# A change to a kernel

A Trainium2 kernel in raw Bass. Each change is traced through the code before it is run; then its result is given, and at the end why.

## The inputs

From the reference program:

~~~python
kernel_name = 'mk_vit_tower_cls_d1_tok_img2048_r4_435e9f'
~~~

The reference program's inputs, by name, type and shape:

~~~text
x: float32 [8, 256, 64, 2]
cls_tok: float32 [1, 1, 512]
L0_tok_log_dt: float32 [256]
L0_tok_B_ri: float32 [256, 64, 2]
L0_tok_inv_A_real: float32 [256, 64]
L0_tok_A_imag: float32 [256, 64]
L0_attn_Wq: float32 [512, 512]
L0_attn_bq: float32 [512]
L0_attn_Wk: float32 [512, 512]
L0_attn_bk: float32 [512]
L0_attn_Wv: float32 [512, 512]
L0_attn_bv: float32 [512]
L0_attn_Wo: float32 [512, 512]
L0_attn_bo: float32 [512]
L0_attn_spiral_weight: float32 [16]
L0_attn_helix_rotation: float32 [512]
L0_ffn_router_w: float32 [512, 8]
L0_ffn_router_b: float32 [8]
L0_ffn_expert_w: float32 [8, 512, 512]
L0_ffn_expert_b: float32 [8, 512]
L0_ffn_out_w: float32 [512, 512]
L0_ffn_out_b: float32 [512]
~~~

## The kernel

This version passes the check below. Parts that the changes do not touch are left out, as marked.

~~~python
from contextlib import ExitStack
import concourse.bass as bass
from concourse import mybir
F32 = mybir.dt.float32
F32R = mybir.dt.float32r
ALU = mybir.AluOpType
ACT = mybir.ActivationFunctionType
AX_X = mybir.AxisListType.X
P = 128
BANK = 512
EPS = 1e-5
TWO_PI_HI = 6.28125
# ... lines 13 to 15 left out
def vit_tower_kernel(nc, x, cls_tok, log_dt, B_ri, inv_A_real, A_imag, Wq, bq, Wk, bk, Wv, bv, Wo, bo,
                     spiral, rot, router_w, router_b, expert_w, expert_b, out_w, out_b, out):
    NB, NH_SSM, NS, _ = x.shape
    D = Wq.shape[0]
    NHEAD = spiral.shape[0]
    DH = D // NHEAD
    NE = router_w.shape[1]
    KC = D // P
# ... lines 24 to 26 left out
    KEYS = BODY + 1
# ... lines 28 to 30 left out
    NBP = D // NA
# ... lines 32 to 37 left out
    TILES = NB * HALVES
# ... lines 39 to 42 left out
    SEL = 2
    NT = TILES + 1
    Y_RING = 4
    USED = -(-SEL * NB * KEYS // P)
    COLS = NT * SEL
# ... lines 48 to 57 stand in the diff
    FIRST_BANKS = (4, 5, 6, 7, 4, 5, 6, 7)
    UNITS = KC * HALVES
    assert S2 == P and NBP * NA == D and NB * NA == 64 and HALVES == 2 and DH == 32
    with ExitStack() as whole:
        def sb(scope, name, shape, dt=F32):
            return scope.enter_context(nc.sbuf_tensor(name, shape, dt))
        def sem(name):
            return whole.enter_context(nc.semaphore(name))
        ps = whole.enter_context(nc.psum_tensor("ps", [P, 8, BANK], F32))
        ident = sb(whole, "ident", [P, P])
        with ExitStack() as in_routing:
            of_place = sb(in_routing, "of_place", [P, COLS, P], F32R)
            of_tile = sb(in_routing, "of_tile", [P, COLS, 2, SLOTS], F32R)
            chosen = sb(in_routing, "chosen", [P, PAD + COLS, NE])
            cum_a = sb(in_routing, "cum_a", [P, PAD + COLS, NE])
            cum_b = sb(in_routing, "cum_b", [P, PAD + COLS, NE])
        with ExitStack() as to_end:
            ow_hi = sb(to_end, "ow_hi", [P, KC, D], F32R)
            with ExitStack() as as_loaded:
                ow = sb(as_loaded, "ow", [P, KC, D])
            ow_lo = sb(to_end, "ow_lo", [P, KC, D], F32R)
            y_rows = sb(to_end, "y_rows", [P, Y_RING, SEL, D])
        with ExitStack() as in_startup:
            zs = sb(in_startup, "zs", [P, NZ, HALVES, 2, NS])
            zt = sb(in_startup, "zt", [P, NZ, HALVES, 2, NS])
            sb(in_startup, "unused", [P, D])
            w_pow = sb(in_startup, "w_pow", [P, HALVES, 2, NA, 2, NS])
            mask = sb(in_startup, "mask", [P, KC, P])
        tok = sb(whole, "tok", [P, TILES + 1, D])
# ... lines 87 to 93 left out
        before = sb(whole, "before", [P, P])
# ... lines 95 to 158 left out
        slots = [ring[:, 0], ring[:, 1], r_low[:, :, :, :].rearrange("p (w m) s n -> p w m s n", w=2)]
# ... lines 160 to 174 left out
        v_sb = sb(at, "v_sb", [P, HALVES, D])
        with ExitStack() as in_first_batch:
            vblk_hi = sb(in_first_batch, "vblk_hi", [P, KC, P], F32R)
            vblk_lo = sb(in_first_batch, "vblk_lo", [P, KC, P], F32R)
            bo_row = sb(in_first_batch, "bo_row", [1, D])
# ... lines 180 to 196 left out
        late = ExitStack()
        prb = sb(late, "prb", [P, 2, HPC, KPAD])
        pts = sb(late, "pts", [P, NHEAD, HALVES, KPAD])
        h_ob = sb(late, "h_ob", [P, HALVES, D])
        ob = sb(late, "ob", [P, D])
        late.close()
        oc_hi, oc_lo = qblk_hi, qblk_lo
        attn.close()
# ... lines 205 to 215 stand in the diff
        rows = sb(ffn, "rows", [P, 4, D])
        ew_hi = sb(ffn, "ew_hi", [P, NE, KC, D], F32R)
        with ExitStack() as in_front:
            xnT = sb(in_front, "xnT", [P, 2, KC, BANK])
        with ExitStack() as in_routing:
# ... lines 221 to 226 stand in the diff
        token_of = sb(ffn, "token_of", [P, SLOTS], mybir.dt.uint32)
        expert_of = sb(ffn, "expert_of", [P, SLOTS], mybir.dt.int32)
        stc = sb(ffn, "stc", [P, 6])
        mvc = sb(ffn, "mvc", [P, 2])
        rsc = sb(ffn, "rsc", [P, 2, HALVES])
        logits = sb(ffn, "logits", [P, NT, NE])
        top8 = sb(ffn, "top8", [P, NT, 8])
        idx8 = sb(ffn, "idx8", [P, NT, 8], mybir.dt.uint32)
        idxf = sb(ffn, "idxf", [P, NT, SEL])
        spread = sb(ffn, "spread", [P, 3, NT])
        row_count = sb(ffn, "row_count", [P, NE])
        tiles_to = sb(ffn, "tiles_to", [P, 2, 4 + NE])
        first_slot = sb(ffn, "first_slot", [P, NE])
        slotf = sb(ffn, "slotf", [P, COLS])
        slot_tile = sb(ffn, "slot_tile", [P, COLS])
        slot_place = sb(ffn, "slot_place", [P, COLS])
        token_tile = sb(ffn, "token_tile", [P, SLOTS])
        tile_expert = sb(ffn, "tile_expert", [P, SLOTS])
# ... lines 245 to 251 stand in the diff
            "pool_angle_step": "a step of the angles' chain",
            "pool_angles": "angles, then the scales and biases of q and k",
            "pool_cls_rstd": "the class row's 1 / sqrt(variance + eps)",
            "pool_e_row": "the row that picks the output bias",
# ... lines 256 to 260 left out
            "pool_key_col": "four heads' probabilities of the class key, for a token tile",
# ... lines 262 to 265 left out
            "pool_out_bias": "a tile with the output bias added, to be kept for the end",
# ... lines 267 to 270 left out
            "act_cls_x": "high, then low part of the class row's column",
            "act_cls_value": "the class value's row, then high and low part of its column",
            "act_bias_high": "high part of v's bias, then its negative",
# ... lines 274 to 279 left out
            "act_tokens_kept": "token values of four channels, half of their rows",
            "act_xT_high": "high part of a turned tile",
            "act_qk_high": "high part of q or k of a chunk",
            "act_exp": "four heads' exponentials and their sums, for a token tile",
# ... lines 284 to 292 left out
            "act_slotT_high": "high part of a turned tile of slots",
            "act_gelu": "results of a tile of slots",
            "act_out_w_high": "high part of the output matrix",
# ... lines 296 to 301 left out
            "dve_r_upper": "two products of the table's upper half",
            "dve_l_product": "two products of coefficient and power, for a batch",
# ... lines 304 to 307 left out
            "dve_spread": "the class query spread over the heads, then the class rows' output",
            "dve_max": "two heads' maxima, for a token tile",
            "dve_recip": "four heads' reciprocal sums, for a token tile",
            "dve_normed": "four heads' probabilities, for a token tile",
# ... lines 312 to 317 left out
            "dve_attn_done": "the class rows after attention: all of it is done",
            "dve_stats2": "a step of the second norm's statistics",
            "dve_xn": "a token tile after the second norm",
            "dve_xnT_kept": "a turned token tile of odd number",
            "dve_route_step": "a step of the routing",
            "dve_logits": "logits of four tiles with the bias",
# ... lines 324 to 330 stand in the diff
            "dve_stores_used": "how many stores of slots hold a token's result",
            "dve_expert_low": "low part of an expert's matrix",
            "dve_slotT_low": "low part of a turned tile of slots",
            "dve_bias_added": "an expert's bias added",
            "dve_out_w_low": "low part of the output matrix",
            "dve_combined": "a step of gating and adding: two a tile",
# ... lines 337 to 340 left out
            "pe_cls_x": "the class row's column, then it less its high part",
            "pe_table_turned": "a bank of turned tables",
            "pe_tokens": "token values of four channels, half of their rows",
            "pe_x_turned": "a turned tile",
            "pe_qk": "q or k of a chunk",
            "pe_cls_value": "the class value's row, its column, then that less its high part",
            "pe_u": "the class value and biases through Wo",
            "pe_scores": "four heads' scores, for a token tile",
# ... lines 349 to 351 left out
            "pe_p_turned": "two heads' P^T of a token tile",
# ... lines 353 to 355 left out
            "pe_cls_projected": "the class rows through Wo",
            "pe_xn_turned": "a turned token tile",
            "pe_logitsT": "logits of four tiles, experts on partitions",
            "pe_logits": "a tile's logits",
            "pe_ranks": "entries in earlier rows, and in all rows",
            "pe_token_of": "tile and place of every slot's token",
            "pe_slot_turned": "a turned tile of slots",
            "pe_expert": "a tile of slots through its expert",
# ... lines 364 to 375 left out
            "loaded_cls": "the class token",
            "loaded_cls_row": "the class token, for its norm",
            "loaded_tokens0": "the first batch's tokens",
            "loaded_near": "the tokens of the rest of the first channels",
            "loaded_far": "the tokens of the other channels",
# ... lines 381 to 387 stand in the diff
        }
        s = {name: sem(name) for name in signals}
        st_h = [sem(f"stored_h{i}") for i in range(2)]
# ... lines 391 to 399 stand in the diff
        xn_dram = nc.dram_tensor("xn_dram", [NT * P, D], F32).ap()
        y_slots = nc.dram_tensor("y_slots", [(SLOTS + SEL) * P, D], F32).ap()
        def store_rows(engine, n, q):
            first, at = (n // 2 - 2) * GROUP * NA, q * 32 + n % 2 * HB
# ... lines 404 to 410 stand in the diff
            with engine.Fori(1, LOOPED) as pair:
                step(2 * pair, 0, False)
                step(2 * pair + 1, 1, False)
            step(NT - 1, 0, False)
# ... lines 415 to 417 left out
        def _(sp):
            whole.enter_context(nc.allow_non_contiguous_dma(reason="a few hundred words of parameters"))
            sp.dma_start(cls_in[0:NB, :], cls_tok[0, :, :].broadcast_to([NB, D])).then_inc(s["loaded_cls_row"], 16)
# ... lines 421 to 438 left out
            for i in range(USED, SLOTS):
                sp.dma_start(y_slots[i * P:(i + 1) * P, :], u_sb[:, :]).then_inc(ld_ew[NE - 1], 16)
# ... lines 441 to 456 left out
            for n in range(4):
                sp.wait_ge(s["act_tokens_kept"], n + 1)
                sp.dma_start(tok0_dram[:, n * HB:(n + 1) * HB, :], so[:, n % 2, :].rearrange("r (h b) -> r h b", h=HB)
                             ).then_inc(s_row[n % 2], 16)
# ... lines 461 to 478 left out
            sp.dma_start(tok[0:NB, CLS, :], cls_tok[0, :, :].broadcast_to([NB, D])).then_inc(s["loaded_cls"], 16)
            def load_expert(e):
                sp.dma_start(ew[:, e, :, :], expert_w[e].rearrange("(k p) d -> p k d", p=P)
                             ).then_inc(ld_ew[e], 16)
            def keep_h(m, st):
                sp.wait_ge(s["pool_out_bias"], 2 * m + st + 1)
                sp.dma_start(h_dram[st * NB + m], h_ob[:, st, :]).then_inc(st_h[st], 16)
            def keep_xn(m, st):
                sp.wait_ge(s["dve_xn"], 2 * m + st + 1)
                t = st * NB + m
                sp.dma_start(xn_dram[t * P:(t + 1) * P, :], tok[:, t, :]).then_inc(s["stored_xn"], 16)
# ... lines 490 to 512 left out
            sp.wait_ge(s["pool_out_bias"], NT)
            sp.dma_start(h_dram[CLS], h_ob[:, 0, :]).then_inc(st_h[0], 16)
            sp.wait_ge(s["dve_xn"], NT)
            sp.dma_start(xn_dram[CLS * P:, :], tok[:, CLS, :]).then_inc(s["stored_xn"], 16)
            sp.wait_ge(s["pe_logits"], NT)
            sp.wait_ge(st_h[0], 16 * (NB + 2))
            sp.wait_ge(st_h[1], 16 * (NB + 1))
            sp.dma_start(eb[:, :, :].rearrange("p e d -> p (e d)"),
# ... lines 521 to 538 stand in the diff
                else:
                    sp.dma_start(out[:, 0, :], of_end(t)[0:NB]).then_inc(s["stored_out"], 16)
            for done in st_y:
                sp.wait_ge(done, 16 * SLOTS // 2)
            sp.wait_ge(s["stored_out"], (TILES + 1) * 16)
        @block.gpsimd
        def _(pool):
# ... lines 546 to 557 left out
            pool.iota(tile_of[:, :], pattern=[[1, NT], [0, SEL]], base=0, channel_multiplier=0,
# ... lines 559 to 572 left out
            pool.tensor_scalar(valid[:, 1:2], valid[:, 0:1], 1.0, None, ALU.subtract).then_inc(s["pool_routing_const"], 1)
# ... lines 574 to 663 left out
            def add_bias(m, st):
                pool.tensor_tensor(h_ob[:, st, :], tok[:, st * NB + m, :], ob[:, :], ALU.add).then_inc(s["pool_out_bias"], 1)
# ... lines 666 to 671 left out
            pool.memset(tok[:, CLS, :], 0.0).then_inc(s["pool_cls_zeroed"], 1)
# ... lines 673 to 685 left out
            pool.tensor_tensor(h_ob[:, 0, :], tok[:, CLS, :], ob[:, :], ALU.add).then_inc(s["pool_out_bias"], 1)
            pool.memset(tiles_to[:, :, 0:4], 0.0).then_inc(s["pool_sums_cleared"], 1)
            pool.wait_ge(s["pe_xn_turned"], NT)
            pool.wait_ge(s["stored_xn"], 16 * NT)
# ... lines 690 to 692 left out
            for i in range(SLOTS):
                if i >= 2:
                    pool.wait_ge(s["pe_slot_turned"], i - 1)
# ... lines 696 to 703 left out
            for t in range(NT):
                if t >= Y_RING:
                    pool.wait_ge(s["dve_combined"], 2 * (t - Y_RING + 1))
                for k in range(SEL):
                    pool.indirect_dma_start(
                        out=y_rows[:, t % Y_RING, k, :], out_offset=None, in_=y_slots,
                        in_offset=bass.IndirectOffsetOnAxis(ap=slot_of[:, SEL * t + k:SEL * t + k + 1], axis=0)
                        ).then_inc(got_y[t % Y_RING], 16)
        @block.scalar
        def _(act):
# ... lines 714 to 719 left out
            act.activation(nident[:, :], ident[:, :], ACT.Copy, scale=-1.0).then_inc(s["act_neg_ident"], 1)
            class_column = ps[:, 4, 0:KC * NB].rearrange("p (k t) -> p k t", k=KC)[:, :, 0:2]
            def w_high(n, dst):
                for ic in range(KC):
                    act.wait_ge(s["pe_w_turned"], n * KC + ic + 1)
                    act.activation(dst[:, ic, :], ps[:, W_BANK[n] + ic, :], ACT.Copy).then_inc(s["act_w_high"], 1)
            def w_low(n, dst):
                for ic in range(KC):
                    act.wait_ge(s["pe_w_rest"], n * KC + ic + 1)
                    act.activation(dst[:, ic, :], ps[:, W_BANK[n] + ic, :], ACT.Copy).then_inc(s["act_w_low"], 1)
# ... lines 730 to 737 left out
            act.activation(xc_hi[:, :, :], class_column, ACT.Copy).then_inc(s["act_cls_x"], 1)
            w_low(1, woT_lo)
            act.wait_ge(s["pe_cls_x"], 2)
            act.activation(xc_lo[:, :, :], class_column, ACT.Copy).then_inc(s["act_cls_x"], 1)
# ... lines 742 to 747 left out
            act.activation(v_row[0:2, :], ps[0:2, 7, :], ACT.Copy).then_inc(s["act_cls_value"], 1)
# ... lines 749 to 753 left out
            act.activation(bvc_hi[:, :], bv_col[:, :], ACT.Copy).then_inc(s["act_bias_high"], 1)
# ... lines 755 to 757 left out
            act.activation(bvc_neg[:, :], bvc_hi[:, :].bitcast(F32), ACT.Copy, scale=-1.0).then_inc(s["act_bias_high"], 1)
            value = ps[:, 5, 0:2 * KC].rearrange("p (k t) -> p k t", k=KC)
            def value_high():
                act.wait_ge(s["pe_cls_value"], 2)
                act.activation(vc_hi[:, :, :], value, ACT.Copy).then_inc(s["act_cls_value"], 1)
# ... lines 763 to 767 left out
            def value_low():
                act.wait_ge(s["pe_cls_value"], 3)
                act.activation(vc_lo[:, :, :], value, ACT.Copy).then_inc(s["act_cls_value"], 1)
# ... lines 771 to 782 left out
            def keep_u():
                for k in range(SEL):
                    act.wait_ge(st_h[k], 16)
                act.wait_ge(ld_ew[NE - 1], 16 * (SLOTS - USED))
                act.wait_ge(s["pe_u"], 1)
                act.activation(u_sb[0:32, :], ps[0:32, 5, :], ACT.Copy).then_inc(s["act_u"], 1)
            def turned(n, dst, col):
                act.wait_ge(s["pe_table_turned"], n + 1)
                act.activation(dst[:, :, col:col + 4], ps[:, n % 4, :].rearrange("p (q h) -> p h q", q=4),
                               ACT.Copy).then_inc(s["act_table_kept"], 1)
# ... lines 793 to 800 left out
            def keep_tokens(*chunks):
                for n in chunks:
                    g = n // 2
                    act.wait_ge(s["pe_tokens"], n + 1)
                    if n >= 2:
                        act.wait_ge(s_row[n % 2], 16 * (n // 2 if n < 6 else 6))
# ... lines 807 to 823 left out
            def hi_xT(n, bank, st):
                act.wait_ge(s["pe_x_turned"], n + 1)
                act.activation(xT_hi[:, :, st * P:st * P + P], ps[:, bank, :].rearrange("p (k t) -> p k t", k=KC),
                               ACT.Copy).then_inc(s["act_xT_high"], 1)
            act.activation(xT_hi[:, :, BODY:KPAD], xc_hi[:, :, :].bitcast(F32), ACT.Copy).then_inc(s["act_xT_high"], 1)
# ... lines 829 to 846 left out
            def keep_pt(c, u, b):
# ... lines 848 to 850 left out
                act.activation(pts[:, slot:slot + 2, :, st * P:(st + 1) * P],
                               ps[:, 4, :].rearrange("p (h t s) -> p h t s", h=2, t=HALVES),
                               ACT.Copy).then_inc(s["act_pT_kept"], 1)
            def keep_v(c, st):
                act.wait_ge(s["pe_values"], c * HALVES + st + 1)
                act.activation(v_sb[:, st, :], ps[:, 7, :], ACT.Copy).then_inc(s["act_v_kept"], 1)
            def hi_ot(c, gr):
                act.wait_ge(s["pe_pv"], c * KC + gr + 1)
                act.activation(oT_hi[:, gr, :], ps[:, 5, 0:BODY], ACT.Copy).then_inc(s["act_oT_high"], 1)
# ... lines 860 to 932 left out
            def hi_expert(e):
                act.wait_ge(ld_ew[e], ew_from[e] + 16)
                act.activation(ew_hi[:, e, :, :], ew[:, e, :, :], ACT.Copy).then_inc(s["act_expert_high"], 1)
# ... lines 936 to 946 left out
            def hi_turned(bank, u, done):
                act.activation(xnT_hi[:, u, :, :], ps[:, bank, :].rearrange("p (k t) -> p k t", k=KC), ACT.Copy
                               ).then_inc(s[done], 1)
            n = 0
            for q, tiles in enumerate(QUADS):
                for j in range(len(tiles)):
                    if j % 2 == 0:
# ... lines 954 to 956 left out
                        act.activation(xnT[:, q % 2, :, j * P:(j + 1) * P],
                                       ps[:, (n + j) % 4, :].rearrange("p (k t) -> p k t", k=KC), ACT.Copy
                                       ).then_inc(s["act_xnT_kept"], 1)
                n += len(tiles)
# ... lines 961 to 963 left out
                act.activation(lgT[:, q % 2, 0:len(tiles) * P], ps[:, 4 + q % 2, 0:len(tiles) * P], ACT.Copy
# ... lines 965 to 967 left out
            act.wait_ge(s["dve_gate_gap"], 1)
            act.activation(spread[:, 1, :], spread[:, 0, :], ACT.Exp).then_inc(s["act_route_exp"], 1)
            for e in range(5, 7):
                hi_expert(e)
# ... lines 972 to 979 stand in the diff
                    act.wait_ge(s["pe_expert"], i - 1)
                hi_turned(4 + u % 2, u % 2, "act_slotT_high")
            def gelu(i, u, first):
                act.wait_ge(s["dve_bias_added"], i + 1)
                if not first:
                    act.wait_ge(st_y[u % 2], 8 * (i - u))
                act.activation(rows[:, 2 + u % 2, :], ps[:, u, :], ACT.Gelu_apprx_tanh).then_inc(s["act_gelu"], 1)
            def store_slots(i, u):
                act.wait_ge(s["act_gelu"], i + 1)
                act.dma_start(y_slots.rearrange("(i p) d -> i p d", p=P)[i], rows[:, 2 + u % 2, :]
                              ).then_inc(st_y[u % 2], 16)
            hi_xs(0, 0, True)
            hi_xs(1, 1, True)
            gelu(0, 0, True)
# ... lines 994 to 999 stand in the diff
                    store_slots(2 * k + u - 1, u + 1)
                    gelu(2 * k + u, u, False)
            hi_xs(SLOTS - 1, 1, False)
# ... lines 1003 to 1007 left out
            def keep_combT(t, u, first):
                act.wait_ge(s["pe_comb_turned"], t + 1)
                if first:
                    act.wait_ge(s["pe_expert"], SLOTS)
                else:
                    act.wait_ge(s["pe_out"], t - 1)
                act.activation(combT_hi[:, u, :, :], ps[:, 4 + u, :].rearrange("p (k t) -> p k t", k=KC), ACT.Copy
# ... lines 1015 to 1017 left out
        def _(dve):
# ... lines 1019 to 1164 left out
            def ln(n, tiles, rows):
                for i, t in enumerate(tiles):
                    dve.bn_stats(lnst[0:rows, i, :], tok[0:rows, t, :]).then_inc(s["dve_ln_step"], 1)
                for i in range(2):
                    dve.wait_ge(s["dve_ln_step"], n * 5 + 2)
                    dve.bn_aggr(lnmv[0:rows, i, :], lnst[0:rows, i, :]).then_inc(s["dve_ln_step"], 1)
                dve.wait_ge(s["dve_ln_step"], n * 5 + 4)
                dve.tensor_scalar(lnr[0:rows, 0, :], lnmv[0:rows, :, 1], EPS, None, ALU.add).then_inc(s["dve_ln_step"], 1)
            def ln_apply(n, tiles, rows):
                dve.wait_ge(s["pool_step"], n + 1)
                for i, t in enumerate(tiles):
                    dve.tensor_scalar(xhat[0:rows, i, :], tok[0:rows, t, :], lnmv[0:rows, i, 0:1],
                                      lnr[0:rows, 1, i:i + 1], ALU.subtract, ALU.mult).then_inc(s["dve_xhat"], 1)
# ... lines 1178 to 1185 left out
            def lo_xT(n, bank, st):
                dve.wait_ge(s["act_xT_high"], n + 2)
                dve.tensor_tensor(xT_lo[:, :, st * P:st * P + P], ps[:, bank, :].rearrange("p (k t) -> p k t", k=KC),
                                  xT_hi[:, :, st * P:st * P + P].bitcast(F32), ALU.subtract).then_inc(s["dve_xT_low"], 1)
# ... lines 1190 to 1229 left out
            def residual_stats(m, st):
                dve.bn_stats(st2[:, st, :], tok[:, st * NB + m, :]).then_inc(s["dve_stats2"], 1)
# ... lines 1232 to 1245 left out
            def before_norm(c, u, first, last):
                if u == 0:
# ... lines 1248 to 1252 left out
                    if not last:
                        dve.bn_stats(lnst[:, 0, :], tok[:, c + 1, :]).then_inc(s["dve_ln_step"], 1)
# ... lines 1255 to 1293 left out
            def after_norm(c, u, first, last):
                if u == 0:
                    if not first:
                        lo_qk(c, 6)
                    if not last:
                        dve.bn_stats(lnst[:, 1, :], tok[:, NB + c + 1, :]).then_inc(s["dve_ln_step"], 1)
                if u == 1 and not last:
                    dve.wait_ge(s["pool_step"], c + 2)
                    for i in range(2):
                        dve.tensor_scalar(xhat[:, i, :], tok[:, i * NB + c + 1, :], lnmv[:, i, 0:1], lnr[:, 1, i:i + 1],
                                          ALU.subtract, ALU.mult).then_inc(s["dve_xhat"], 1)
# ... lines 1305 to 1370 left out
            def lo_expert(e):
                dve.wait_ge(s["act_expert_high"], e + 1)
                dve.tensor_tensor(ew_lo[:, e, :, :], ew[:, e, :, :], ew_hi[:, e, :, :].bitcast(F32), ALU.subtract
                                  ).then_inc(s["dve_expert_low"], 1)
# ... lines 1375 to 1387 left out
            dve.tensor_tensor(tok[0:NB, CLS, :], ps[0:NB, 6, :], tok[0:NB, CLS, :], ALU.add).then_inc(s["dve_attn_done"], 1)
            dve.wait_ge(s["dve_attn_done"], 1)
            dve.bn_stats(stc[:, :], tok[:, CLS, :]).then_inc(s["dve_stats2"], 1)
# ... lines 1391 to 1398 left out
            dve.wait_ge(s["pool_out_bias"], NT)
            dve.tensor_scalar(tok[:, CLS, :], tok[:, CLS, :], mvc[:, 0:1], rsc[:, 1, 0:1], ALU.subtract, ALU.mult
                              ).then_inc(s["dve_xn"], 1)
            def lo_turned(bank, u, done):
                dve.tensor_tensor(xnT_lo[:, u, :, :], ps[:, bank, :].rearrange("p (k t) -> p k t", k=KC),
                                  xnT_hi[:, u, :, :].bitcast(F32), ALU.subtract).then_inc(s[done], 1)
            n_route = [0]
            def then(ins):
# ... lines 1407 to 1444 left out
            then(dve.tensor_copy(idxf[:, :, :], idx8[:, :, 0:SEL]))
            then(dve.tensor_scalar(idxf[:, CLS, :], idxf[:, CLS, :], valid[:, 0:1], valid[:, 1:2], ALU.mult, ALU.add))
            dve.wait_ge(s["pool_sums_cleared"], 4)
            picked = chosen[:, PAD:, :]
            then(dve.tensor_tensor(picked, bc(iota_e[:, :].unsqueeze(1), [P, COLS, NE]),
                                   bc(idxf[:, :, :].rearrange("p t k -> p (t k)").unsqueeze(2), [P, COLS, NE]),
# ... lines 1451 to 1453 left out
            dve.tensor_tensor(spread[:, 0, :], top8[:, :, 1], top8[:, :, 0], ALU.subtract).then_inc(s["dve_gate_gap"], 1)
            level, a, b = 1, chosen, cum_a
            while level < COLS:
                then(dve.tensor_tensor(b[:, PAD:, :], a[:, PAD:, :], a[:, PAD - level:PAD - level + COLS, :], ALU.add))
                level, a, b = 2 * level, b, (cum_b if b is cum_a else cum_a)
            dve.wait_ge(s["pe_ranks"], 1)
            then(dve.tensor_scalar(tiles_to[:, 0, 4:], ps[:, 1, 0:NE], P / 2 - 0.5, 1.0 / P, ALU.add, ALU.mult))
            then(dve.tensor_scalar(tiles_to[:, 0, 4:], tiles_to[:, 0, 4:], ROUND_MAGIC, ROUND_MAGIC, ALU.add, ALU.subtract))
            for i, level in enumerate((1, 2, 4)):
                x, y = tiles_to[:, i % 2, :], tiles_to[:, (i + 1) % 2, :]
                then(dve.tensor_tensor(y[:, 4:], x[:, 4:], x[:, 4 - level:4 - level + NE], ALU.add))
            then(dve.scalar_tensor_tensor(out=first_slot[:, :], in0=tiles_to[:, 1, 3:3 + NE], scalar=float(P),
                                          in1=ps[:, 0, 0:NE], op0=ALU.mult, op1=ALU.add))
            z = b[:, PAD:, :]
            then(dve.tensor_tensor(z, a[:, PAD:, :], bc(first_slot[:, :].unsqueeze(1), [P, COLS, NE]), ALU.add))
            then(dve.tensor_tensor(z, z, picked, ALU.mult))
            then(dve.tensor_reduce(slotf[:, :], z, AX_X, ALU.add))
            then(dve.tensor_tensor(slotf[:, COLS - SEL:], slotf[:, COLS - SEL:], spare[:, :], ALU.add))
            then(dve.tensor_scalar(slot_tile[:, :], slotf[:, :], -P / 2 - 0.5, 1.0 / P, ALU.add, ALU.mult))
            then(dve.tensor_scalar(slot_tile[:, :], slot_tile[:, :], ROUND_MAGIC, ROUND_MAGIC, ALU.add, ALU.subtract))
            dve.tensor_tensor(hit[:, :, :], bc(iota_i[:, :].unsqueeze(1), [P, COLS, SLOTS]),
                              bc(slot_tile[:, :].unsqueeze(2), [P, COLS, SLOTS]), ALU.is_equal).then_inc(s["dve_hit"], 1)
            then(dve.scalar_tensor_tensor(out=slot_place[:, :], in0=slot_tile[:, :], scalar=-float(P), in1=slotf[:, :],
                                          op0=ALU.mult, op1=ALU.add))
# ... lines 1478 to 1484 stand in the diff
            then(dve.tensor_scalar(slot_of[:, :], slotf[:, :], -1.0, None, ALU.add))
            then(dve.tensor_tensor(reached[:, :, :], bc(iota_i[:, :].unsqueeze(2), [P, SLOTS, NE - 1]),
                                   bc(tiles_to[:, 1, 4:4 + NE - 1].unsqueeze(1), [P, SLOTS, NE - 1]), ALU.is_ge))
            then(dve.tensor_reduce(tile_expert[:, :], reached[:, :, :], AX_X, ALU.add))
            dve.tensor_copy(expert_of[:, :], tile_expert[:, :]).then_inc(s["dve_expert_of"], 1)
# ... lines 1490 to 1495 stand in the diff
                                     in1=ps[:, 2, SLOTS:2 * SLOTS], op0=ALU.mult, op1=ALU.add
                                     ).then_inc(s["dve_token_of"], 1)
            dve.wait_ge(s["act_route_exp"], 1)
# ... lines 1499 to 1505 stand in the diff
                lo_turned(4 + u % 2, u % 2, "dve_slotT_low")
            def add_bias(i, u):
                e = dve.value_load(expert_of[0:1, bass.ds(i, 1)], min_val=0, max_val=NE - 1)
                dve.wait_ge(s["pe_expert"], i + 1)
                dve.tensor_tensor(ps[:, u, :], ps[:, u, :], eb[:, e, :], ALU.add).then_inc(s["dve_bias_added"], 1)
# ... lines 1511 to 1523 stand in the diff
                for u in range(2):
# ... lines 1525 to 1530 stand in the diff
                dve.wait_ge(s["act_combT_high"], t + 1)
                dve.tensor_tensor(combT_lo[:, u, :, :], ps[:, 4 + u, :].rearrange("p (k t) -> p k t", k=KC),
                                  combT_hi[:, u, :, :].bitcast(F32), ALU.subtract).then_inc(s["dve_combT_low"], 1)
# ... lines 1534 to 1540 stand in the diff
                                  ).then_inc(s["dve_combined"], 1)
                dve.wait_ge(s["dve_combined"], 2 * t + 1)
                dve.scalar_tensor_tensor(out=comb[:, u, :], in0=y_rows[:, t % Y_RING, 1, :], scalar=gates[:, t, 1:2],
                                         in1=comb[:, u, :], op0=ALU.mult, op1=ALU.add).then_inc(s["dve_combined"], 1)
                if not (first and u == 0):
                    lo_combT(t - 1, (u + 1) % 2)
# ... lines 1547 to 1558 stand in the diff
            residual_out(NT - 2, 1)
            residual_out(NT - 1, 0)
        @block.tensor
        def _(pe):
# ... lines 1563 to 1616 left out
            def tokens(*chunks):
# ... lines 1618 to 1710 left out
            def scores(c, u):
# ... lines 1712 to 1714 left out
                for a, b in ((q_hi, k_hi), (q_lo, k_hi), (q_hi, k_lo)):
                    for j in range(HPC):
                        rows = slice(j * DH, (j + 1) * DH)
# ... lines 1718 to 1890 left out
            def logits_of(q, tiles):
# ... lines 1892 to 1896 left out
                w = len(tiles) * P
# ... lines 1898 to 1901 left out
            def sum_chunks(q, tiles):
# ... lines 1903 to 1905 left out
                for j, t in enumerate(tiles):
# ... lines 1907 to 1912 left out
            for q, tiles in enumerate(QUADS):
                for t in tiles:
# ... lines 1915 to 1920 left out
                    turn(tok[:, t], n % 4).then_inc(s["pe_xn_turned"], 1)
# ... lines 1922 to 1924 left out
                logits_of(q, tiles)
            sum_chunks(len(QUADS) - 1, QUADS[-1])
            pe.wait_ge(s["dve_row_count"], 1)
            pe.matmul(ps[:, 0, 0:NE], before[:, :], row_count[:, :], start=True, stop=True)
# ... lines 1929 to 1936 stand in the diff
            def turn_xs(i, u):
                pe.wait_ge(got_x[u % 2], 8 * (i - u % 2) + 16)
                turn(rows[:, u % 2], 4 + u % 2).then_inc(s["pe_slot_turned"], 1)
            def expert(i, u, first):
                e = pe.value_load(expert_of[0:1, bass.ds(i, 1)], min_val=0, max_val=NE - 1)
                if first:
                    pe.wait_ge(s["dve_expert_low"], e + 1)
                elif not isinstance(i, int) and u == 0:
                    pe.wait_ge(s["dve_expert_low"], NE)
# ... lines 1946 to 1948 left out
                for k in range(KC):
                    mm = split3(ps[:, u, :], (xnT_hi[:, u, k, :], xnT_lo[:, u, k, :]),
                                (ew_hi[:, e, k, :], ew_lo[:, e, k, :]), k == 0, k == KC - 1)
                mm.then_inc(s["pe_expert"], 1)
# ... lines 1953 to 1965 left out
            def project_out(t, u):
                pe.wait_ge(s["dve_combT_low"], t + 1)
                for k in range(KC):
                    mm = split3(ps[:, 6 + u, :], (combT_hi[:, u, k, :], combT_lo[:, u, k, :]),
                                (ow_hi[:, k, :], ow_lo[:, k, :]), k == 0, k == KC - 1)
                mm.then_inc(s["pe_out"], 1)
            def back(t, u, first):
                pe.wait_ge(s["dve_combined"], 2 * t + 2)
                turn(comb[:, u], 4 + u).then_inc(s["pe_comb_turned"], 1)
                if not (first and u == 0):
                    project_out(t - 1, (u + 1) % 2)
            pe.wait_ge(s["dve_out_w_low"], 1)
            tiles_in_pairs(pe, back)
            pe.wait_ge(s["dve_out"], NT - 2)
# ... lines 1980 to 2003 left out
~~~

## The check

Each version is built for the chip and then run in the instruction-level simulator with its race detector on. The run must end, and the outputs must be finite and agree with the reference within bounds. A version can fail by a data race, a semaphore race, a deadlock, NaN or inf, wrong values, a read of memory that it has not written, or a refusal by the build. The simulator fills memory that was never written with NaN and refuses most reads of bytes that still belong to an earlier tile. The race detector takes semaphore waits and drains, with what follows from them, as order. Queue order serves between TensorE's matmuls and transposes, except in the row-tile case below; on another engine it does not order a compute instruction's write after an earlier compute instruction's read, whatever the distance. It also counts as data races, when nothing orders them, two engines on one PSUM bank and 32-partition quadrant, reads included; two matmuls from different row tiles of one tiling mode into one bank and quadrant; and two Pool instructions in which different Q7 cores both read or both write the same 16 partitions, the cores being counted from each operand's start partition. A wait on an engine's compute instruction covers its earlier compute instructions. Most reads of SBUF or PSUM bytes last written under another tensor's name are refused, padding included.

## Change 1, to the kernel above

~~~diff
--- before.py
+++ after.py
@@ -48,10 +48,8 @@
     SLOTS = (SEL * NB * KEYS + NE * (P - 1)) // P
     LOOPED = NT // 2
     PAD = 1 << (COLS - 1).bit_length() - 1
-    EARLY_H = 2
-    SPLIT = 24
+    SPLITS = (0, 8, 16, 24)
     LOWS_IN_ATTENTION = 3
-    LOWS_IN_ROUTING = 5
     QUADS = [[2 * q, NB + 2 * q, 2 * q + 1, NB + 2 * q + 1] for q in range(NB // 2)] + [[CLS]]
     assert SLOTS % 4 == 0 and NT % 2 == 1
     W_BANK = (4, 0, 4, 0)
@@ -205,11 +203,6 @@
         ffn = whole
         with ExitStack() as as_loaded:
             ew = sb(as_loaded, "ew", [P, NE, KC, D])
-        with ExitStack() as at_end:
-            combT_hi = sb(at_end, "combT_hi", [P, 2, KC, P], F32R)
-            combT_lo = sb(at_end, "combT_lo", [P, 2, KC, P], F32R)
-            comb = sb(at_end, "comb", [P, 2, D])
-            h_late = sb(at_end, "h_late", [P, NT - EARLY_H, D])
         ew_lo = sb(ffn, "ew_lo", [P, NE, KC, D], F32R)
         with ExitStack() as in_front:
             lgT = sb(in_front, "lgT", [P, 2, BANK])
@@ -221,6 +214,7 @@
             hit = sb(in_routing, "hit", [P, COLS, SLOTS])
         xnT_hi = sb(ffn, "xnT_hi", [P, 2, KC, P], F32R)
         xnT_lo = sb(ffn, "xnT_lo", [P, 2, KC, P], F32R)
+        combT_hi, combT_lo, comb = xnT_hi, xnT_lo, rows[:, 0:2]
         eb = sb(ffn, "eb", [P, NE, D])
         gates = sb(ffn, "gates", [P, NT, SEL])
         slot_of = sb(ffn, "slot_of", [P, COLS], mybir.dt.uint32)
@@ -245,7 +239,6 @@
         reached = sb(ffn, "reached", [P, SLOTS, NE - 1])
         pairs_used = sb(ffn, "pairs_used", [P, 2])
         stores_used = sb(ffn, "stores_used", [P, 1], mybir.dt.int32)
-        h_early = sb(ffn, "h_early", [P, EARLY_H, D])
         signals = {
             "pool_cls_zeroed": "the class tile's rows are zero",
             "pool_u_zeroed": "the class value's rows are zero",
@@ -324,7 +317,7 @@
             "dve_row_count": "a row's number of entries for each expert",
             "dve_gate_gap": "second logits less first ones",
             "dve_hit": "the slots' tiles, one-hot",
-            "dve_onehot": "the slots' tiles times the tokens' tiles, then two pieces of the slots' places, one-hot",
+            "dve_onehot": "the slots' tiles times the tokens' tiles, then pieces of the slots' places, one-hot",
             "dve_token_of": "the token of every slot",
             "dve_expert_of": "the expert of every tile of slots",
             "dve_gates": "the gates",
@@ -381,7 +374,7 @@
             "loaded_router": "the router",
             "loaded_out_bias": "the output bias",
             "loaded_biases": "the experts' biases",
-            "loaded_h": "the first token tiles, back for the end",
+            "loaded_h": "token tiles, back for the end",
             "stored_xn": "normed token tiles",
             "loaded_out_w": "the output matrix",
             "stored_out": "finished rows",
@@ -391,9 +384,9 @@
         got_x = [sem(f"got_x{i}") for i in range(2)]
         st_y = [sem(f"st_y{i}") for i in range(2)]
         got_y = [sem(f"got_y{i}") for i in range(Y_RING)]
-        ld_ew = [sem(f"loaded_expert{e}_or_tile") for e in range(NE)]
-        s_row = ld_ew[Y_RING:Y_RING + 2]
-        ew_from = [0] * Y_RING + [16 * 10] * 2 + [0, 16 * (SLOTS - USED)]
+        ld_ew = [sem(f"loaded_expert{e}") for e in range(NE)]
+        s_row = ld_ew[4:6]
+        ew_from = [0] * 4 + [16 * 10] * 2 + [0, 16 * (SLOTS - USED)]
         tok0_dram = nc.dram_tensor("tok0_dram", [P, P // 2, NBP], F32).ap()
         tok1_dram = nc.dram_tensor("tok1_dram", [NB * NA, P, NBP], F32).ap()
         h_dram = nc.dram_tensor("h_dram", [NT, P, D], F32).ap()
@@ -404,7 +397,7 @@
             engine.dma_start(tok1_dram[first:first + GROUP * NA, at:at + HB, :],
                              so[q * 32:(q + 1) * 32, n % 2, :].rearrange("r (h b) -> r h b", h=HB)).then_inc(s_row[n % 2], 16)
         def of_end(t):
-            return h_early[:, t, :] if t < EARLY_H else h_late[:, t - EARLY_H, :]
+            return tok[:, t, :]
         def tiles_in_pairs(engine, step):
             step(0, 0, True)
             step(1, 1, True)
@@ -521,18 +514,14 @@
                          expert_b.rearrange("e d -> (e d)").rearrange("(a n) -> a n", a=1).broadcast_to([P, NE * D])
                          ).then_inc(s["loaded_biases"], 16)
             sp.wait_ge(s["dve_token_of"], 1)
+            sp.wait_ge(s["pe_slot_turned"], 3)
             sp.dma_start(ow[:, :, :], out_w.rearrange("(k p) d -> p k d", p=P)).then_inc(s["loaded_out_w"], 16)
-            for t in range(EARLY_H):
-                sp.dma_start(h_early[:, t, :], h_dram[t]).then_inc(s["loaded_h"], 16)
-            sp.wait_ge(s["pe_expert"], SLOTS)
-            def load_h(t):
-                sp.dma_start(h_late[:, t - EARLY_H, :], h_dram[t]).then_inc(ld_ew[(t - EARLY_H) % Y_RING], 16)
-            for t in range(EARLY_H, EARLY_H + Y_RING):
-                load_h(t)
+            sp.wait_ge(s["dve_expert_low"], NE)
+            for t in range(NT):
+                sp.wait_ge(s["pe_expert"], t + 2)
+                sp.dma_start(of_end(t), h_dram[t]).then_inc(s["loaded_h"], 16)
             for t in range(TILES + 1):
                 sp.wait_ge(s["dve_out"], t + 1)
-                if EARLY_H <= t < NT - Y_RING:
-                    load_h(t + Y_RING)
                 if t < TILES:
                     st = t // NB
                     sp.dma_start(out[t % NB, 1 + st * P:1 + st * P + P, :], of_end(t)).then_inc(s["stored_out"], 16)
@@ -972,8 +961,6 @@
             act.wait_ge(s["dve_hit"], 1)
             act.activation(of_tile[:, :, 1, :], hit[:, :, :], ACT.Copy, scale=part[:, 0:1]).then_inc(s["act_places"], 1)
             hi_expert(NE - 1)
-            act.wait_ge(s["loaded_out_w"], 16)
-            act.activation(ow_hi[:, :, :], ow[:, :, :], ACT.Copy).then_inc(s["act_out_w_high"], 1)
             def hi_xs(i, u, first):
                 act.wait_ge(s["pe_slot_turned"], i + 1)
                 if not first:
@@ -994,6 +981,8 @@
             hi_xs(2, 0, False)
             store_slots(0, 0)
             gelu(1, 1, True)
+            act.wait_ge(s["loaded_out_w"], 16)
+            act.activation(ow_hi[:, :, :], ow[:, :, :], ACT.Copy).then_inc(s["act_out_w_high"], 1)
             with act.Fori(1, SLOTS // 2 - 1) as k:
                 for u in range(2):
                     hi_xs(2 * k + u + 1, u + 1, False)
@@ -1478,7 +1467,7 @@
             dve.wait_ge(s["dve_hit"], 1)
             dve.tensor_tensor(of_tile[:, :, 0, :], hit[:, :, :], bc(tile_of[:, :].unsqueeze(2), [P, COLS, SLOTS]),
                               ALU.mult).then_inc(s["dve_onehot"], 1)
-            for c0, c1 in ((0, SPLIT), (SPLIT, COLS)):
+            for c0, c1 in zip(SPLITS, SPLITS[1:] + (COLS,)):
                 shape = [P, c1 - c0, P]
                 dve.tensor_tensor(of_place[:, c0:c1, :], bc(iota_p[:, :].unsqueeze(1), shape),
                                   bc(slot_place[:, c0:c1].unsqueeze(2), shape), ALU.is_equal).then_inc(s["dve_onehot"], 1)
@@ -1490,6 +1479,7 @@
             then(dve.tensor_scalar(pairs_used[:, 0:1], tiles_to[:, 1, 3 + NE:4 + NE], 0.5, 0.25, ALU.mult, ALU.add))
             then(dve.tensor_scalar(pairs_used[:, 1:2], pairs_used[:, 0:1], ROUND_MAGIC, ROUND_MAGIC, ALU.add, ALU.subtract))
             dve.tensor_scalar(stores_used[:, :], pairs_used[:, 1:2], 16.0, None, ALU.mult).then_inc(s["dve_stores_used"], 1)
+            lo_expert(LOWS_IN_ATTENTION)
             dve.wait_ge(s["pe_token_of"], 1)
             then(dve.tensor_copy(token_tile[:, :], ps[:, 2, 0:SLOTS]))
             dve.scalar_tensor_tensor(out=token_of[:, :], in0=token_tile[:, :], scalar=float(P),
@@ -1499,7 +1489,7 @@
             then(dve.tensor_scalar(spread[:, 2, :], spread[:, 1, :], 1.0, None, ALU.add))
             then(dve.reciprocal(gates[:, :, 0], spread[:, 2, :]))
             dve.tensor_tensor(gates[:, :, 1], gates[:, :, 0], spread[:, 1, :], ALU.mult).then_inc(s["dve_gates"], 1)
-            for e in range(LOWS_IN_ATTENTION, LOWS_IN_ROUTING):
+            for e in range(LOWS_IN_ATTENTION + 1, NE - 1):
                 lo_expert(e)
             def lo_xs(i, u):
                 dve.wait_ge(s["act_slotT_high"], i + 1)
@@ -1511,13 +1501,9 @@
             dve.wait_ge(s["dve_expert_of"], 1)
             lo_xs(0, 0)
             lo_xs(1, 1)
-            for e in range(LOWS_IN_ROUTING, NE):
-                lo_expert(e)
+            lo_expert(NE - 1)
             dve.wait_ge(s["loaded_biases"], 16)
             add_bias(0, 0)
-            dve.wait_ge(s["act_out_w_high"], 1)
-            dve.tensor_tensor(ow_lo[:, :, :], ow[:, :, :], ow_hi[:, :, :].bitcast(F32), ALU.subtract
-                              ).then_inc(s["dve_out_w_low"], 1)
             lo_xs(2, 0)
             add_bias(1, 1)
             with dve.Fori(1, SLOTS // 2 - 1) as k:
@@ -1525,6 +1511,9 @@
                     lo_xs(2 * k + u + 1, u + 1)
                     add_bias(2 * k + u, u)
             lo_xs(SLOTS - 1, 1)
+            dve.wait_ge(s["act_out_w_high"], 1)
+            dve.tensor_tensor(ow_lo[:, :, :], ow[:, :, :], ow_hi[:, :, :].bitcast(F32), ALU.subtract
+                              ).then_inc(s["dve_out_w_low"], 1)
             add_bias(SLOTS - 2, 0)
             add_bias(SLOTS - 1, 1)
             def lo_combT(t, u):
@@ -1534,7 +1523,7 @@
             def combine(t, u, first):
                 dve.wait_ge(got_y[t % Y_RING], 32 * (t // Y_RING + 1))
                 if first:
-                    dve.wait_ge(s["pe_expert"], SLOTS)
+                    dve.wait_ge(s["pe_slot_turned"], SLOTS)
                 else:
                     dve.wait_ge(s["pe_comb_turned"], t - 1)
                 dve.tensor_scalar(comb[:, u, :], y_rows[:, t % Y_RING, 0, :], gates[:, t, 0:1], None, ALU.mult
@@ -1547,12 +1536,10 @@
                 if not first:
                     residual_out(t - 2, u)
             def residual_out(t, u):
-                if t >= EARLY_H:
-                    dve.wait_ge(ld_ew[(t - EARLY_H) % Y_RING], 16 * ((t - EARLY_H) // Y_RING + 2))
                 dve.wait_ge(s["pe_out"], t + 1)
                 dve.tensor_tensor(of_end(t), ps[:, 6 + u, :], of_end(t), ALU.add).then_inc(s["dve_out"], 1)
             dve.wait_ge(s["dve_gates"], 1)
-            dve.wait_ge(s["loaded_h"], 16 * EARLY_H)
+            dve.wait_ge(s["loaded_h"], 16 * NT)
             for t in range(NT):
                 combine(t, t % 2, t < 2)
             lo_combT(NT - 1, 0)
@@ -1929,8 +1916,8 @@
             pe.matmul(ps[:, 1, 0:NE], all_one[:, :], row_count[:, :], start=True, stop=True).then_inc(s["pe_ranks"], 1)
             pe.wait_ge(s["act_places"], 1)
             for c in range(COLS):
-                if c in (0, SPLIT):
-                    pe.wait_ge(s["dve_onehot"], 2 if c == 0 else 3)
+                if c in SPLITS:
+                    pe.wait_ge(s["dve_onehot"], 2 + SPLITS.index(c))
                 mm = pe.matmul(ps[:, 2, 0:2 * SLOTS], of_place[:, c, :], of_tile[:, c, :, :],
                                start=(c == 0), stop=(c == COLS - 1))
             mm.then_inc(s["pe_token_of"], 1)
~~~

### Trace

1. The diff, hunk by hunk.
- Constants: `SPLITS = (0, 8, 16, 24)` replaces `SPLIT`; `EARLY_H` and `LOWS_IN_ROUTING` go.
- The `at_end` block (`combT_hi`, `combT_lo`, `comb`, `h_late`) goes; `combT_hi, combT_lo, comb = xnT_hi, xnT_lo, rows[:, 0:2]`; `h_early` goes.
- Signal texts change; `ld_ew` loses its tile role, while `s_row = ld_ew[4:6]` and `ew_from` keep their values.
- `of_end(t)` becomes `tok[:, t, :]`.
- SP: the `ow` load also waits `pe_slot_turned` 3; all `NT` residual tiles are loaded with waits on `dve_expert_low` and `pe_expert`.
- ACT: the `ow_hi` copy moves after `gelu(1, 1, True)`.
- DVE: four one-hot pieces; `lo_expert` calls regrouped; `ow_lo` moved after the loop; `combine` waits `pe_slot_turned`; `residual_out` loses its wait; `loaded_h` is awaited at `16 * NT`.
- PE: `dve_onehot` waits for four pieces.

2. Sizes. `ew_from` has eight entries, so NE = 8. `W_BANK`, the 512-column banks and `ps[:, u, :]` as a full output row give D = 512, KC = 4. With NB = 8, TILES = 16, NT = 17, COLS = 34. KEYS = 257 gives SLOTS = (4112 + 1016) // 128 = 40 and USED = 33. These meet `SLOTS % 4 == 0` and odd NT. KEYS rests on BODY being two tiles of 128, which `HALVES` supports. Memory only shrinks.

3. One-hot pieces. `zip(SPLITS, SPLITS[1:] + (COLS,))` gives (0,8), (8,16), (16,24), (24,34). The product raises `dve_onehot` to 1, the pieces to 2, 3, 4, 5. PE waits `2 + SPLITS.index(c)` at c = 0, 8, 16, 24, so 2, 3, 4, 5. Each wait covers exactly the columns it needs. Closed.

4. Expert low parts. Three come in attention, then `lo_expert(3)`, then 4, 5, 6, then `lo_expert(7)`. Total 8 = NE, in index order. ACT issues experts 5 and 6 and then `hi_expert(NE - 1)` before `hi_xs(0)`, with no wait on the moved DVE calls. `lo_expert(3)` waits `act_expert_high` 4, which precedes the routing exponentials. No cycle.

5. `comb` on `rows[:, 0:2]`. These bytes are read by `turn(rows[:, u % 2], ...)`, raising `pe_slot_turned`. `combine` first waits `pe_slot_turned` at 40, so the last turn is done. Later tiles wait `pe_comb_turned` at t - 1, as the double buffer needs. Closed.

6. `combT` on `xnT_hi`/`xnT_lo`. `keep_combT` waits `pe_expert` at SLOTS for the first two trips, and `expert` is the reader of both tensors. DVE's last `lo_xs(39)` read precedes `pe_expert` 40. `lo_combT` writes only after `act_combT_high`. The shapes `[P, 2, KC, P]` and F32R are the same as before. Closed.

7. The `ow` load and a cycle. SP waits `pe_slot_turned` 3. ACT waits `loaded_out_w` only after `hi_xs(2)` and `gelu(1)`, and turn 2 needs no output weight. `expert(2)` needs `slotT_low` 3, produced before `add_bias(1)`. The load can therefore go out. DVE's wait on `act_out_w_high` is after its loop, and ACT posts that before its own loop. No cycle.

8. Does SP's residual loop end? For t = 0..16 it waits `pe_expert` 2..18, below 40, and `dve_expert_low` 8 is reached before `add_bias(0)`. DVE waits `loaded_h` 272 = 16 × 17. The counts agree.

9. Is `tok` dead when the loads start? Its last old readers are the `xn_dram` stores and PE turns. Pool waits `pe_xn_turned` NT and `stored_xn` 16 × NT before gathering slots, and `pe_expert` follows from those gathers. The old token values are dead. The question left is what else lives at the same bytes.

10. Where does `tok` lie? After `ident`, the blocks `in_routing`, `to_end` and `in_startup` are each opened and closed, then `tok = sb(whole, "tok", ...)`. Leaving each block frees its tensors, so each block begins at the byte where `tok` begins. The reuse is certain in kind: `ew` and `ew_lo` are 65536 B each and depend on the same release.

11. Offsets from that base. `ow_hi` is 4 × 512 × 4 = 8192 B: 0 to 8192. `ow` is 8192 to 16384, and `ow_lo` takes the same bytes. `y_rows` is 4 × 2 × 2048 = 16384 B: 16384 to 32768. `tok` is 17 × 2048 = 34816 B. The routing block is 17408 + 10880 + 3 × 2112 = 34624 B, which just fits under `tok` and agrees with the reading. So `tok` tiles 0–3 are `ow_hi`, 4–7 are `ow`/`ow_lo`, 8–15 are `y_rows`. The old `h_early` and `h_late` lay outside these bytes.

12. First collision. SP issues `sp.dma_start(of_end(t), h_dram[t])` for t = 0 once `pe_expert` is 2, writing bytes 0 to 2048. ACT writes `ow_hi[:, :, :]`, bytes 0 to 8192, after `gelu(1, 1, True)`, which waits `dve_bias_added` 2, which waits `pe_expert` 2. Both follow the same event. Does anything order them? SP does not wait `act_out_w_high`. ACT waits `loaded_out_w`, whose DMA SP issues before the tile load, and never `loaded_h`. Neither order follows: two writers are unordered on one memory.

13. Trip t = 1 waits `pe_expert` 3, from `expert(2)`, fed by `hi_xs(2)`, issued on ACT before the `ow_hi` copy. That write is unordered too. At t = 2, `pe_expert` 4 needs `hi_xs(3)`, inside ACT's loop after the copy, so it is ordered but still overwrites `ow_hi`.

14. Later consequences. Tiles 4–7 land at `pe_expert` 6 to 9, over `ow`. DVE now reads `ow` for `ow_lo` only after its loop, near slot 39, so it meets bytes last written as `tok`, a refused read. PE would later read `ow_hi` bytes holding residuals, and the gathers into `y_rows` spoil residual tiles 8–15. As the Trainium skill's DMA page says, a DMA's data is known to have landed only by its full semaphore count, so issue order repairs nothing.

15. Weighing. Slicing, expert order, `comb` and `combT` aliases and semaphore counts hold. The reuse of `tok` for residuals collides with the live `to_end` tensors. The earliest collision is the DMA into `tok` tile 0 against ACT's `ow_hi` write, unordered on every schedule. The read of `ow` comes dozens of slots later, and is the second candidate if the race were not reported first. The forecast is a data race.

Verdict before the run: it fails with a data race (chance of passing: 3 in 100).

### Result

The version failed with a data race.

~~~text
RaceCondition: Single-core race (core 0)
WRITE(ow_hi) without proper synchronization with prior op WRITE(tok) that updates loaded_h to 16, but this WRITE only waited on loaded_h >= 0. The prior op is SDMA packets on HWDGE queue of SP (qSPDynamicHW) engines 0,1,2,3,4,5,6,7,8,9,10,11,12,13,14,15 (#111 on engine 0).
Prior Instruction I-227 :  SP DMACopy wait:S[pe_expert]>=2 out=[dt.float32@tok_set:[[8704, 128], [1, 512]]] in=[dt.float32@h_dram_set:[[512, 128], [1, 512]]] queue=qSPDynamicHW mode=Copy oob_is_err=True cce_op=AluOpType.bypass single_packet=False ant_dge_precooked=True  update:S[loaded_h]+=16
Current Instruction I-1768 : ACT Activation wait:S[loaded_out_w]>=16 out=[dt.float32r@ow_hi_set:[[2048, 128], [1, 2048]]] in=[dt.float32@ow_set:[[2048, 128], [1, 2048]], 0, 1, 0] func=ActivationFunctionType.Copy  update:S[act_out_w_high]++1
~~~

## Trying a fix

Step 12 found it: I-227, SP's load of `tok` tile 0 after `pe_expert` 2, and I-1768, ACT's `ow_hi` write without `loaded_h`, are unordered. Waits cannot save bytes live as `ow_hi`, `ow` or `y_rows`; residuals need separate bytes, and `ew_lo`'s are dead after `pe_expert` reaches `SLOTS`.

~~~diff
--- before.py
+++ after.py
@@ -204,4 +204,6 @@
         with ExitStack() as as_loaded:
             ew = sb(as_loaded, "ew", [P, NE, KC, D])
+        with ExitStack() as at_end:
+            h_end = sb(at_end, "h_end", [P, NT, D])
         ew_lo = sb(ffn, "ew_lo", [P, NE, KC, D], F32R)
         with ExitStack() as in_front:
@@ -398,5 +400,5 @@
                              so[q * 32:(q + 1) * 32, n % 2, :].rearrange("r (h b) -> r h b", h=HB)).then_inc(s_row[n % 2], 16)
         def of_end(t):
-            return tok[:, t, :]
+            return h_end[:, t, :]
         def tiles_in_pairs(engine, step):
             step(0, 0, True)
@@ -518,6 +520,6 @@
             sp.dma_start(ow[:, :, :], out_w.rearrange("(k p) d -> p k d", p=P)).then_inc(s["loaded_out_w"], 16)
             sp.wait_ge(s["dve_expert_low"], NE)
+            sp.wait_ge(s["pe_expert"], SLOTS)
             for t in range(NT):
-                sp.wait_ge(s["pe_expert"], t + 2)
                 sp.dma_start(of_end(t), h_dram[t]).then_inc(s["loaded_h"], 16)
             for t in range(TILES + 1):
~~~

`h_end` takes 34816 of the 65536 bytes shared by `ew` and `ew_lo`, so the space total does not grow. The last expert matmul precedes every load, and DVE still awaits 16 × 17 on `loaded_h`. DVE's `add_bias(SLOTS - 1, 1)` precedes `combine`, which protects the new `comb` and `combT` aliases. No cycle appears. The main risk is a left-out line that hides a second fault of the aliases or the moved `ow_lo`. Chance of passing: 87 in 100.

The patched version passed the check.

The run confirms the separate residual buffer: the race on `ow_hi` is gone and no second fault shows in the simulator; the patched version was not run on a chip. This is a cure. It gives up the reload during the expert loop, since all 17 tiles now wait for `pe_expert` at `SLOTS`, and the reuse of `tok`. The `comb` and `combT` aliases and the moved `ow_lo` passed with the rest; no run tested them alone.

## Why change 1 failed

The deciding rule comes from the code's nested scopes: a closed scope's bytes go to the next tensor, whatever both are used for later. `to_end` closes before `tok = sb(whole, "tok", ...)`, so the bytes that its tensors share with `tok` can hold only one of them at a time. Before the change, residuals came back into `h_early` and `h_late`, so none met the output weights. On a chip, either order of the two writes would destroy the weights or the residual.

The trace in hindsight. The forecast was right. Steps 10 to 12 decided it: the layout, tile 0 against `ow_hi`, and the missing wait.

Step 10 is false in one remark: "`ew` and `ew_lo` are 65536 B each and depend on the same release". The sizes hold (8 × 4 × 512 × 4), but both are allocated after `attn.close()`, with `tok` still held in `whole`; they do not use that release.

The result settles NT = 17 and the overlap of `ow_hi` with `tok`. The later faults of steps 13 and 14 were not reached by the run; the patched version has none of them, since its residuals are in `h_end`. Its edits do not touch the aliases of steps 5 and 6, which passed as part of the whole. KEYS and SLOTS in step 2 rest on a left-out BODY.

To carry over. When a change moves late loads into a long-lived buffer, lay out the closed scopes that share its bytes and check that every tensor there is dead when each load is issued, with waits that order its last use before the load. A wait alone does not save a tensor that is still to be read.
